# A change to a kernel

A Trainium2 kernel in raw Bass. Each change is traced through the code before it is run; then its result is given, and at the end why.

## The inputs

From the reference program:

~~~python
kernel_name = 'mk_xattn_ffn_d2_seqx_r4_1d689b'
~~~

The reference program's inputs, by name, type and shape:

~~~text
x: float32 [4, 1024, 256]
ctx_1024: float32 [4, 77, 256]
mask_BxSxS2_ff0: float32 [4, 1024, 77]
L0_xattn_Wq: float32 [256, 256]
L0_xattn_bq: float32 [256]
L0_xattn_Wk: float32 [256, 256]
L0_xattn_bk: float32 [256]
L0_xattn_Wv: float32 [256, 256]
L0_xattn_bv: float32 [256]
L0_xattn_Wo: float32 [256, 256]
L0_xattn_bo: float32 [256]
L0_ffn_proj_w: float32 [6, 256]
L0_ffn_anchors: float32 [6, 6]
L0_ffn_routing_temp: float32 []
L0_ffn_w1: float32 [6, 256, 128]
L0_ffn_w2: float32 [6, 128, 256]
L1_xattn_w_q: float32 [256, 256]
L1_xattn_w_kv: float32 [256, 32]
L1_xattn_w_concat: float32 [256, 256]
L1_ffn_w1: float32 [256, 1024]
L1_ffn_b1: float32 [1024]
L1_ffn_w2: float32 [1024, 256]
L1_ffn_b2: float32 [256]
~~~

## The kernel

This version passes the check below. Parts that the changes do not touch are left out, as marked.

~~~python
import concourse.bass as bass
from concourse import mybir
from contextlib import ExitStack
F32 = mybir.dt.float32
F32R = mybir.dt.float32r
I32 = mybir.dt.int32
I16 = mybir.dt.int16
U16 = mybir.dt.uint16
ALU = mybir.AluOpType
ACT = mybir.ActivationFunctionType
AX = mybir.AxisListType
B, S, D = 4, 1024, 256
T = 77
H, DH = 16, 16
P = 128
N = 512
NT = N // P
BLOCKS = B * S // N
C = D // P
HC = H // C
PAIRS = HC // 2
E, DE = 6, 128
F = 1024
FC = F // P
EPS = 1e-5
TO_256TH = 1.5 * 2.0 ** 15
SEGMENT = 0.25
FIXED_ONE = 2.0 ** 18
TO_FIXED = 1.5 * 2.0 ** 33
# ... lines 30 to 32 left out
BT = B * T
# ... lines 34 to 42 left out
        return self.nc.alloc_sbuf_tensor_at(name, shape, dt, offset=SBUF + offset)
class Norm:
# ... lines 45 to 88 left out
    def norm(self, act, n, tiles=range(NT)):
# ... lines 90 to 93 left out
        for t in tiles:
            last = self.nc.scalar.activation(self.xn[:, t:t + 1, first:], self.tile(n, t)[:, :, first:], ACT.Identity,
                                             bias=self.shift[:, t, :], scale=self.rstd[:, t, :])
# ... lines 97 to 101 left out
    def turn(self, pe, n, c, bank):
        pe.wait_ge(self.normed, n + 1)
        for t in range(NT):
            last = self.nc.tensor.transpose(bank[:, t * P:(t + 1) * P], self.xn[:, t, c * P:(c + 1) * P], self.ident[:, :])
# ... lines 106 to 109 left out
    def rest(self, dve, n, c, bank, xh, xl):
        dve.wait_ge(self.xh_ready, C * n + c + 1)
        self.nc.vector.tensor_tensor(xl[:, c, :], bank[:, :], xh[:, c, :].bitcast(F32), ALU.subtract).then_inc(self.xl_ready, 1)
    def project(self, out, wh, wl, cols, xh, xl, first=True):
        ops = [(w[:, c, cols], a[:, c, :]) for c in range(C) for w, a in ((wh, xh), (wl, xh), (wh, xl))]
        for k, (w, a) in enumerate(ops):
            last = self.nc.tensor.matmul(out, w, a, start=(first and k == 0), stop=(k == len(ops) - 1))
# ... lines 117 to 133 left out
class Attention:
# ... lines 135 to 175 left out
        self.added = sem("added")
# ... lines 177 to 235 left out
    def add_bias(self, pool, G):
        pool.wait_ge(self.norm.normed, G + 1)
        for k in range(2):
            start = G * NT + 2 * k
            tiles = self.norm.x[:, start:start + 2, :]
            self.nc.gpsimd.tensor_tensor(tiles, tiles, self.bo[:].unsqueeze(1).to_broadcast([P, 2, D]), ALU.add).then_inc(self.biased, 1)
            pool.wait_ge(self.biased, 2 * G + k + 1)
    def leading(self, act, G, c):
        act.wait_ge(self.q_done, C * G + c + 1)
        need(act, self.stacked[c], self.STACK_INC * G)
        if G < BLOCKS:
            self.nc.scalar.activation(self.qh[:, c, :], self.W[c][:, :], ACT.Identity,
                                      bias=self.cols[:, 0, c:c + 1]).then_inc(self.qh_ready, 1)
# ... lines 249 to 263 left out
    def rest(self, dve, G, c):
        dve.wait_ge(self.qh_ready, C * G + c + 1)
        need(dve, self.stacked[c], self.STACK_INC * G)
        if G < BLOCKS:
            self.nc.vector.scalar_tensor_tensor(self.ql[:, c, :], self.W[c][:, :], self.cols[:, 0, c:c + 1],
                                                self.qh[:, c, :].bitcast(F32), ALU.add, ALU.subtract).then_inc(self.ql_ready, 1)
        else:
            self.nc.vector.tensor_tensor(self.ql[:, c, :], self.W[c][:, :], self.qh[:, c, :].bitcast(F32),
                                         ALU.subtract).then_inc(self.ql_ready, 1)
    def take_maxima(self, dve, G, units, banks):
        for u in units:
            t, c, half = u // 4, u % 4 // 2, u % 2
# ... lines 276 to 296 left out
    def add(self, dve, G, k):
        dve.wait_ge(self.out_done, 2 * G + k + 1)
        if G < BLOCKS:
            dve.wait_ge(self.biased, 2 * G + k + 1)
        start = G % BLOCKS * NT + 2 * k
        tiles = self.norm.x[:, start:start + 2, :]
        self.nc.vector.tensor_tensor(tiles, tiles, self.W[k][:, :].rearrange("p (t d) -> p t d", t=2),
                                     ALU.add).then_inc(self.added, 1)
# ... lines 305 to 307 left out
    def max_unit(self, pe, layer, G, u, banks):
        t, c, half = u // 4, u % 4 // 2, u % 2
# ... lines 310 to 314 left out
        bank = banks[u % len(banks)][:, 0:4 * T]
        tile = slice(t * P, (t + 1) * P)
        keys = layer.kblk[:, c % layer.kc, self.batch(G), 4 * half:4 * half + 4, :]
        last = self.nc.tensor.matmul(bank, self.qh[:, c, tile], keys, start=True, stop=not layer.masked)
        if layer.masked:
            pe.wait_ge(self.mask_ready, 3 * G + 1)
            last = self.nc.tensor.matmul(bank, self.mh[:, tile], self.id5[:, 0:4 * T], start=False, stop=True)
        last.then_inc(self.max_scores, 1)
    def turn_maxima(self, pe, G, bank):
        pe.wait_ge(self.max_taken, 16 * (G + 1))
        for t in range(NT):
            last = self.nc.tensor.transpose(bank[0:H, t * P:(t + 1) * P], self.mx[:, t, :], self.norm.ident[:, :])
        last.then_inc(self.mt_done, 1)
    def score(self, pe, layer, G, i):
# ... lines 329 to 340 left out
        last = self.nc.tensor.matmul(out, layer.kst[rows, layer.stack(c * HC + 2 * k + par), b * T:(b + 1) * T],
                                     self.qst[rows, self.slot(G), c * PAIRS + k, :], start=True, stop=not layer.masked)
        if layer.masked:
            last = self.nc.tensor.matmul(out, self.id5[:, 4 * T:5 * T], self.mm[:, G % 2, :], start=False, stop=True)
        last.then_inc(self.scores, 1)
    def weigh(self, pe, layer, G, q):
# ... lines 347 to 349 left out
        for k in range(4):
            last = self.nc.tensor.matmul(self.U[32 * k:32 * k + 32, :],
# ... lines 352 to 354 left out
    def output(self, pe, layer, G, k):
        nc = self.nc
        pe.wait_ge(self.ol_ready, C * (G + 1))
        for t in range(2):
            tile = slice((2 * k + t) * P, (2 * k + t + 1) * P)
            for c in range(C):
                for a, w in ((self.oh, layer.woh), (self.oh, layer.wol), (self.ol, layer.woh)):
                    last = nc.tensor.matmul(self.W[k][:, t * D:(t + 1) * D], a[:, c, tile], w[:, c, :],
# ... lines 363 to 365 left out
class Experts:
    POOLED = (3, 5)
    R = 3
    def __init__(self, nc, sem, place, norm, ps, m):
        self.nc, self.norm = nc, norm
        self.HID, self.OUT, self.RZ, self.RD = ps[2:4], ps[4:6], ps[6], ps[7]
        self.w1h, self.w1l = place.at("ew1h", m["ew1h"], [P, C, E * DE], F32R), place.at("ew1l", m["ew1l"], [P, C, E * DE], F32R)
        self.w2raw = place.at("ew2raw", m["ew2raw"], [P, E, D], F32)
        self.w2h, self.w2l = place.at("ew2h", m["ew2h"], [P, E, D], F32R), place.at("ew2l", m["ew2l"], [P, E, D], F32R)
# ... lines 375 to 389 left out
        self.tempc, self.clip, self.half = small("tempc", [P, 1], F32), small("clip", [P, 1], F32), small("half", [P, 1], F32)
# ... lines 391 to 415 left out
        self.hid_done = sem("ehid_done")
# ... lines 417 to 420 left out
        self.added = sem("eadded")
# ... lines 422 to 457 left out
    def split_w2(self, dve):
        dve.wait_ge(self.w2_in, 16)
        self.nc.vector.tensor_copy(self.w2h[:], self.w2raw[:]).then_inc(self.w2h_ready, 1)
        dve.wait_ge(self.w2h_ready, 1)
        self.nc.vector.tensor_tensor(self.w2l[:], self.w2raw[:], self.w2h[:].bitcast(F32), ALU.subtract).then_inc(self.w2_ready, 1)
    def split_router(self, dve):
# ... lines 464 to 469 left out
        self.nc.vector.tensor_tensor(self.pl[:], self.projf[:], self.ph[:].bitcast(F32), ALU.subtract).then_inc(self.router_ready, 1)
    def router(self, dve, g):
        nc = self.nc
        dve.wait_ge(self.dot_done, g + 1)
        nc.vector.tensor_scalar(self.logit[:], self.RD[:, 0:NT * E].rearrange("p (t e) -> p t e", e=E), 6.0, self.half[:, 0:1],
                                ALU.subtract, ALU.mult).then_inc(self.logit_ready, 1)
# ... lines 476 to 490 left out
    def share(self, dve, g):
# ... lines 492 to 501 left out
        nc.vector.tensor_tensor(self.weight[:, g % 2, :, :], self.exs[:], self.rtotal[:].to_broadcast([P, NT, E]),
                                ALU.mult).then_inc(self.weight_ready, 1)
        dve.wait_ge(self.weight_ready, g + 1)
    def rest(self, dve, g, e):
        dve.wait_ge(self.hh_ready, E * g + e + 1)
        need(dve, self.out_done, 2 * (E * g + e - self.R + 1))
        self.nc.vector.tensor_tensor(self.hl[:, e % self.R, :], self.h[:, e % 2, :], self.hh[:, e % self.R, :].bitcast(F32),
                                     ALU.subtract).then_inc(self.hl_ready[0], 1)
    def add(self, dve, g, e):
        for k in range(2):
            dve.wait_ge(self.out_done, 2 * (E * g + e) + k + 1)
            need(dve, self.added, 2 * (E * g + e) + k - 1)
            for t in range(2):
                tile = self.norm.tile(g, 2 * k + t)
                part = self.OUT[k][:, t * D:(t + 1) * D].rearrange("p (t d) -> p t d", t=1)
                last = self.nc.vector.scalar_tensor_tensor(tile, part, self.weight[:, g % 2, 2 * k + t, e:e + 1], tile,
                                                           ALU.mult, ALU.add)
            last.then_inc(self.added, 1)
    def project(self, pe, g):
        pe.wait_ge(self.norm.xl_ready, C * (LN_EXP + g + 1))
        need(pe, self.q_ready, g)
        self.norm.project(self.RZ[0:E, :], self.ph, self.pl, slice(0, E), self.xh[g % 2], self.xl[g % 2]).then_inc(self.z_done, 1)
    def compare(self, pe, g):
        pe.wait_ge(self.q_ready, g + 1)
        need(pe, self.logit_ready, g)
        for t in range(NT):
            last = self.nc.tensor.matmul(self.RD[:, t * E:(t + 1) * E], self.q[:, t * P:(t + 1) * P], self.anchors[:, :],
                                         start=True, stop=True)
        last.then_inc(self.dot_done, 1)
    def hidden(self, pe, g, e):
        pe.wait_ge(self.norm.xl_ready, C * (LN_EXP + g + 1))
        need(pe, self.hh_ready, E * g + e - 1)
        self.norm.project(self.HID[e % 2][:, :], self.w1h, self.w1l, slice(e * DE, (e + 1) * DE), self.xh[g % 2],
                          self.xl[g % 2]).then_inc(self.hid_done, 1)
    def output(self, pe, g, e):
        self.wait_rest(pe, g, e)
        for k in range(2):
            need(pe, self.added, 2 * (E * g + e - 1) + k + 1)
            for t in range(2):
                tile = slice((2 * k + t) * P, (2 * k + t + 1) * P)
                for j, (a, w) in enumerate(((self.hh, self.w2h), (self.hh, self.w2l), (self.hl, self.w2h))):
                    last = self.nc.tensor.matmul(self.OUT[k][:, t * D:(t + 1) * D], a[:, e % self.R, tile], w[:, e, :],
                                                 start=(j == 0), stop=(j == 2))
            last.then_inc(self.out_done, 1)
class FeedForward:
    R = 4
    ON_DVE = (1, 4)
    def __init__(self, nc, sem, place, norm, ps, m):
        self.nc, self.norm = nc, norm
        self.LN, self.HID, self.OUT = ps[0], ps[2:4], ps[4:8]
        self.YR = [self.OUT[3]] * FC + [ps[1]] * ((BLOCKS - 1) * FC)
        self.w1h, self.w1l = place.at("fw1h", m["fw1h"], [P, C, F], F32R), place.at("fw1l", m["fw1l"], [P, C, F], F32R)
        self.w2h, self.w2l = place.at("fw2h", m["fw2h"], [P, FC, D], F32R), place.at("fw2l", m["fw2l"], [P, FC, D], F32R)
        self.rows = place.at("frows", m["frows"], [1, D], F32)
        self.row0 = place.at("frow0", m["frow0"], [P, F], F32)
        self.bias2 = place.at("fbias2", m["fbias2"], [P, 2, D], F32R)
        self.ones = place.at("fones", m["fones"], [P, N], F32R)
        self.segment = place.at("fsegment", m["fsegment"], [P, 1], F32)
        self.xh = [place.at(f"fxh{k}", m[f"fxh{k}"], [P, C, N], F32R) for k in range(2)]
        self.xl = [place.at(f"fxl{k}", m[f"fxl{k}"], [P, C, N], F32R) for k in range(2)]
        R = self.R
        fixed = place.at("ffixed", m["ffixed"], [P, R, N], I32)
        self.fixed = fixed
        self.halves = fixed[:].bitcast(I16).rearrange("p r (n k) -> p r n k", k=2)
        self.fractions = fixed[:].bitcast(U16).rearrange("p r (n k) -> p r n k", k=2)
        self.g0, self.g1 = place.at("fg0", m["fg0"], [P, R, N], F32), place.at("fg1", m["fg1"], [P, R, N], F32)
        self.rise, self.part = place.at("frise", m["frise"], [P, 2, N], F32), place.at("fpart", m["fpart"], [P, 2, N], F32)
        self.y = place.at("fy", m["fy"], [P, 2, N], F32)
        self.yh, self.yl = place.at("fyh", m["fyh"], [P, R, N], F32R), place.at("fyl", m["fyl"], [P, R, N], F32R)
# ... lines 571 to 583 left out
        self.hid_done = sem("fhid_done")
        self.fixed_ready = sem("ffixed_ready")
        self.g_ready = sem("fg_ready")
        self.rise_ready = sem("frise_ready")
        self.part_ready = sem("fpart_ready")
        self.y_ready = [sem(f"fy_ready{i}") for i in range(2)]
        self.yr_ready = sem("fyr_ready")
        self.yh_ready = sem("fyh_ready")
        self.yl_ready = sem("fyl_ready")
        self.used = sem("fused")
# ... lines 594 to 604 stand in the diff
        self.nc.gpsimd.tensor_tensor(self.rise[:, k % 2, :], self.g1[:, k % self.R, :], self.g0[:, k % self.R, :],
                                     ALU.subtract).then_inc(self.rise_ready, 1)
        pool.wait_ge(self.rise_ready, k + 1)
    def grow(self, pool, k):
        pool.wait_ge(self.part_ready, k + 1)
        need(pool, self.yr_ready, k - 1)
        self.nc.gpsimd.tensor_tensor(self.y[:, k % 2, :], self.part[:, k % 2, :], self.g0[:, k % self.R, :],
                                     ALU.add).then_inc(self.y_ready[0], 1)
        self.wait_y(pool, k)
    def gelus(self, act, k):
        act.wait_ge(self.fixed_ready, k + 1)
        self.wait_y(act, k - self.R)
        index = self.halves[:, k % self.R, :, 1]
        self.nc.scalar.activation(self.g0[:, k % self.R, :], index, ACT.Gelu, scale=SEGMENT)
        self.nc.scalar.activation(self.g1[:, k % self.R, :], index, ACT.Gelu, bias=self.segment[:, 0:1],
                                  scale=SEGMENT).then_inc(self.g_ready, 1)
    def leading(self, act, k):
        self.wait_y(act, k)
        need(act, self.yl_ready, k)
        self.nc.scalar.activation(self.YR[k][:, :], self.y[:, k % 2, :], ACT.Copy, bias=TO_256TH).then_inc(self.yr_ready, 1)
        act.wait_ge(self.yr_ready, k + 1)
# ... lines 626 to 633 stand in the diff
        dve.wait_ge(self.hid_done, k + 1)
        need(dve, self.part_ready, k - self.R + 1)
        need(dve, self.g_ready, k - self.R + 1)
        self.nc.vector.tensor_scalar(self.fixed[:, k % self.R, :], self.HID[k % 2][:, :], TO_FIXED, TO_FIXED, ALU.add,
                                     ALU.subtract).then_inc(self.fixed_ready, 1)
    def interpolate(self, dve, k):
        dve.wait_ge(self.rise_ready, k + 1)
        self.wait_y(dve, k - 2)
        self.nc.vector.scalar_tensor_tensor(self.part[:, k % 2, :], self.fractions[:, k % self.R, :, 0], 2.0 ** -16,
                                            self.rise[:, k % 2, :], ALU.mult, ALU.mult).then_inc(self.part_ready, 1)
    def finish(self, dve, k):
        dve.wait_ge(self.part_ready, k + 1)
        need(dve, self.yr_ready, k - 1)
        self.nc.vector.tensor_tensor(self.y[:, k % 2, :], self.part[:, k % 2, :], self.g0[:, k % self.R, :],
                                     ALU.add).then_inc(self.y_ready[1], 1)
    def rest(self, dve, k):
        dve.wait_ge(self.yh_ready, k + 1)
        need(dve, self.used, k - self.R + 1)
        self.nc.vector.scalar_tensor_tensor(self.yl[:, k % self.R, :], self.YR[k][:, :], TO_256TH,
                                            self.yh[:, k % self.R, :].bitcast(F32),
                                            ALU.subtract, ALU.subtract).then_inc(self.yl_ready, 1)
    def add(self, dve, g, k):
        dve.wait_ge(self.r_ready, 2 * g + k + 1)
        start = g * NT + 2 * k
        tiles = self.norm.x[:, start:start + 2, :]
        rounded = self.OUT[2 * (g % 2) + k][:, :].rearrange("p (t d) -> p t d", t=2)
        self.nc.vector.scalar_tensor_tensor(tiles, rounded, TO_256TH, tiles, ALU.subtract, ALU.add).then_inc(self.added, 1)
    def hidden(self, pe, k):
        g, c = divmod(k, FC)
        pe.wait_ge(self.norm.xl_ready, C * (LN_FFN + g + 1))
        need(pe, self.fixed_ready, k - 1)
        cols = slice(c * P, (c + 1) * P)
        self.norm.project(self.HID[k % 2][:, :], self.w1h, self.w1l, cols, self.xh[g % 2],
                          self.xl[g % 2]).then_inc(self.hid_done, 1)
    def output(self, pe, k):
        nc = self.nc
        g, c = divmod(k, FC)
        pe.wait_ge(self.yl_ready, k + 1)
        if c == 0:
            need(pe, self.added, 2 * (g - 1))
            for i in range(2):
                nc.tensor.matmul(self.OUT[2 * (g % 2) + i][:, :], self.ones[:, 0:P], self.bias2[:].rearrange("r k d -> r (k d)"),
                                 start=True, stop=False)
        for t in range(NT):
            for a, w in ((self.yh, self.w2h), (self.yh, self.w2l), (self.yl, self.w2h)):
                last = nc.tensor.matmul(self.OUT[2 * (g % 2) + t // 2][:, t % 2 * D:(t % 2 + 1) * D],
                                        a[:, k % self.R, t * P:(t + 1) * P], w[:, c, :], start=False,
                                        stop=(c == FC - 1 and t % 2 == 1 and a is self.yl))
        last.then_inc(self.used, 1)
# ... lines 683 to 702 left out
def build(nc, d, out):
    m, at0, at1 = memory_map()
    place = Places(nc)
    with ExitStack() as stack:
        def sem(n):
            return stack.enter_context(nc.semaphore(n))
# ... lines 709 to 718 left out
        ff = FeedForward(nc, sem, place, norm, ps, m)
# ... lines 720 to 747 left out
        FIRST_MAX = (ps[2], ps[3], ps[6], ps[7])
        FIRST_MAX1 = (ps[6], ps[7], ps[2], ps[3])
        with nc.Block() as block:
            @block.sync
            def _(sp):
# ... lines 753 to 763 left out
                for c in range(C):
                    for par in range(2):
                        for k, part in enumerate((l0.kh, l0.kl, l0.kh)):
                            sp.dma_start(l0.kst[32 * k + 16 * par:32 * k + 16 * par + 16, c * HC + par:(c + 1) * HC:2, :].bitcast(F32),
                                         part[64 * par:64 * par + 64, c, :].bitcast(F32)).then_inc(kst_in[c], 16)
# ... lines 769 to 773 left out
                for b in range(2, B):
                    tiles = slice(2 * b * NT, 2 * (b + 1) * NT)
                    sp.dma_start(x[:, tiles, :], d["x"][:, tiles, :]).then_inc(xr_in, 16)
# ... lines 777 to 804 left out
                for par in range(2):
                    for k, part in enumerate((l1.kh, l1.kl, l1.kh)):
                        sp.dma_start(l1.kst[32 * k + 16 * par:32 * k + 16 * par + 16, par, :].bitcast(F32),
                                     part[64 * par:64 * par + 64:4, 0, :].bitcast(F32)).then_inc(kst1_in, 16)
# ... lines 809 to 814 left out
                sp.wait_ge(ex.added, ALL_EXP)
                sp.dma_start(ff.row0[:], d["mlp_w1_0"].to_broadcast([P, F])).then_inc(ff.row0_in, 16)
                sp.dma_start(ff.rows[:], d["mlp_b2"]).then_inc(ff.rows_in, 16)
                for G in range(BLOCKS, 2 * BLOCKS):
                    n = G + 1
                    if n < 2 * BLOCKS:
                        for c in range(C):
                            att.stack_queries(sp, n, c)
                        att.stack_maxima(sp, n)
# ... lines 824 to 833 stand in the diff
                nc.gpsimd.memset(ones_row[:], 1.0).then_inc(cleared, 1)
                pool.wait_ge(cleared, 1)
                nc.gpsimd.memset(l0.vall[:], 0.0).then_inc(v_clear, 1)
                pool.wait_ge(v_clear, 1)
                nc.gpsimd.memset(l0.vall[0:T, :, :, DH:DH + 1], 1.0).then_inc(v_clear, 1)
                pool.wait_ge(v_clear, 2)
                norm.invert(pool, 0)
# ... lines 841 to 851 left out
                for head in range(H):
                    c, h = divmod(head, HC)
                    nc.gpsimd.tensor_tensor(l0.kblk[:, c, 1:B, h, :],
                                            l0.kh[:, c, T:BT].bitcast(F32).rearrange("p (b t) -> p b t", b=B - 1),
                                            hsel[:, h:h + 1].unsqueeze(2).to_broadcast([P, B - 1, T]), ALU.mult).then_inc(kblk_more, 1)
                    pool.wait_ge(kblk_more, head + 1)
                pool.wait_ge(woh_ready, 1)
                nc.gpsimd.tensor_tensor(l0.wol[:], wo0, l0.woh[:].bitcast(F32), ALU.subtract).then_inc(wol_ready, 1)
# ... lines 860 to 883 left out
                for g in range(BLOCKS):
# ... lines 885 to 888 left out
                    if g == 1:
                        pool.wait_ge(att.added, 2 * BLOCKS)
# ... lines 891 to 896 left out
                    if g == 2:
                        pool.wait_ge(kt1_ready, 2)
                        nc.gpsimd.tensor_tensor(l1.kl[:], l1.kt[:], l1.kh[:].bitcast(F32), ALU.subtract).then_inc(kl1_ready, 1)
                        pool.wait_ge(kl1_ready, 1)
                    if g == 4:
                        pool.wait_ge(wh1_ready, 1)
                        nc.gpsimd.tensor_tensor(l1.wql[:], wq1, l1.wqh[:].bitcast(F32), ALU.subtract).then_inc(wl1_ready, 1)
                        pool.wait_ge(wl1_ready, 1)
                    if g == 5:
                        pool.wait_ge(wh1_ready, 2)
                        nc.gpsimd.tensor_tensor(l1.wol[:], wo1, l1.woh[:].bitcast(F32), ALU.subtract).then_inc(wl1_ready, 1)
                        pool.wait_ge(wl1_ready, 2)
                pool.wait_ge(ex.added, ALL_EXP)
# ... lines 910 to 913 left out
                nc.gpsimd.memset(ff.segment[:], SEGMENT).then_inc(ff.cleared, 1)
                pool.wait_ge(ff.cleared, 3)
                for G in range(BLOCKS, 2 * BLOCKS):
                    norm.invert(pool, LN_ATT1 + G - BLOCKS + 2)
                    if G == BLOCKS:
                        pool.wait_ge(ff.w1_in, 16)
                        pool.wait_ge(ff.row0_in, 16)
                        for c in (1, 0):
                            nc.gpsimd.tensor_tensor(fw1[:, c, :], fw1[:, c, :], ff.row0[:], ALU.subtract).then_inc(ff.shifted, 1)
# ... lines 923 to 930 left out
                    if G in (BLOCKS + 1, BLOCKS + 2):
                        for c in range(C):
                            k = 2 * (G - BLOCKS - 1) + c
                            cols = slice(512 * (k % 2), 512 * (k % 2) + 512)
                            pool.wait_ge(ff.w1h_ready, k + 1)
                            nc.gpsimd.tensor_tensor(ff.w1l[:, k // 2, cols], fw1[:, k // 2, cols], ff.w1h[:, k // 2, cols].bitcast(F32),
                                                    ALU.subtract).then_inc(ff.w1_ready, 1)
                            pool.wait_ge(ff.w1_ready, k + 1)
                    if G in (BLOCKS + 4, BLOCKS + 5):
                        for c in range(C):
                            k = 2 * (G - BLOCKS - 4) + c
                            part = slice(2 * k, 2 * k + 2)
                            pool.wait_ge(ff.w2h_ready, k + 1)
                            nc.gpsimd.tensor_tensor(ff.w2l[:, part, :], fw2[:, part, :], ff.w2h[:, part, :].bitcast(F32),
                                                    ALU.subtract).then_inc(ff.w2_ready, 1)
                            pool.wait_ge(ff.w2_ready, k + 1)
                for c in range(C):
# ... lines 948 to 960 stand in the diff
                act.dma_start(ctx[:], rows_of(d["ctx"])).then_inc(k_in, 16)
                act.dma_start(hsel[:], d["headsel"]).then_inc(k_in, 16)
                act.dma_start(att.cols[:], d["cols"]).then_inc(k_in, 16)
                act.dma_start(wv0, rows_of(d["wv0"])).then_inc(vo_in, 16)
                act.dma_start(rows[:], d["rows"]).then_inc(vo_in, 16)
                act.dma_start(wo0, rows_of(d["wo0"])).then_inc(vo_in, 16)
                act.dma_start(msel[:], d["minus"]).then_inc(vo_in, 16)
                act.dma_start(att.bo[:], d["bo"].to_broadcast([P, D])).then_inc(att.bo_in, 16)
                act.wait_ge(q_in, 32)
                nc.scalar.activation(l0.wqh[:], wq0, ACT.Copy).then_inc(wqh_ready, 1)
                norm.norm(act, 0)
                act.wait_ge(c_in, 32)
                nc.scalar.activation(att.id5[:], id5f[:], ACT.Copy).then_inc(id5_ready, 1)
# ... lines 974 to 977 left out
                for par in range(2):
                    nc.scalar.activation(l0.kst[96:P, par::2, :].rearrange("p h (b t) -> p h b t", t=T),
                                         klowf[96:P, par, :].unsqueeze(1).unsqueeze(1).to_broadcast([32, HC, B, T]),
                                         ACT.Copy).then_inc(kst_const, 1)
# ... lines 982 to 984 left out
                for k in range(2):
                    act.wait_ge(v_done, k + 1)
                    nc.scalar.activation(l0.vall[0:T, 2 * k:2 * k + 2, :, 0:DH],
                                         att.SC[k][0:T, :].rearrange("t (b h d) -> t b h d", b=2, d=DH), ACT.Copy).then_inc(v_ready, 1)
# ... lines 989 to 991 left out
                nc.scalar.activation(l0.woh[:], wo0, ACT.Copy).then_inc(woh_ready, 1)
# ... lines 993 to 1018 left out
                for g in range(BLOCKS):
                    nm = LN_EXP + g + 1
                    for e in range(E):
# ... lines 1022 to 1029 left out
                        if g == 2 and e == 4:
                            act.wait_ge(k1_done, 1)
                            act.wait_ge(l1_clear, 3)
                            nc.scalar.activation(l1.kt[:, 0, :], ex.RD[:, 64:64 + BT], ACT.Copy, scale=DH ** -0.5).then_inc(kt1_ready, 1)
                            nc.scalar.activation(l1.kh[:, 0, :], ex.RD[:, 64:64 + BT], ACT.Copy, scale=DH ** -0.5).then_inc(kt1_ready, 1)
                            nc.scalar.activation(l1.vall[0:T, :, 0, 0:DH],
                                                 ex.RD[0:T, 384:384 + B * DH].rearrange("t (b d) -> t b d", d=DH),
                                                 ACT.Copy).then_inc(kv1_taken, 1)
                            act.wait_ge(kt1_ready, 2)
                        if g == 3 and e in (1, 2, 3, 4):
                            for h in (2 * (e - 1), 2 * (e - 1) + 1):
                                nc.scalar.activation(l1.kblk[:, 0, :, h, :], l1.kh[:, 0, :].bitcast(F32).rearrange("p (b t) -> p b t", t=T),
                                                     ACT.Copy, scale=hsel[:, h:h + 1]).then_inc(kblk1_ready, 1)
                        if g == 4 and e == 0:
                            act.wait_ge(l1_in, 64)
                            nc.scalar.activation(l1.wqh[:], wq1, ACT.Copy).then_inc(wh1_ready, 1)
                        if g == 4 and e == 4:
                            nc.scalar.activation(l1.woh[:], wo1, ACT.Copy).then_inc(wh1_ready, 1)
                        if g == 5 and e == 4:
                            for par in range(2):
                                rows_at = l1.kst[96:98, par, :]
                                nc.scalar.activation(rows_at, rows_at.bitcast(F32), ACT.Identity,
                                                     bias=msel[96:98, par:par + 1]).then_inc(kst1_const, 1)
# ... lines 1053 to 1058 left out
                for G in range(BLOCKS, 2 * BLOCKS):
                    p, n, nm = G - 1, G + 1, LN_ATT1 + G - BLOCKS + 2
                    for h in range(H):
# ... lines 1062 to 1077 left out
                        if G in (BLOCKS + 1, BLOCKS + 2) and h in (7, 14):
                            k = 2 * (G - BLOCKS - 1) + h // 14
                            if k == 0:
                                act.wait_ge(ff.shifted, 2)
                                act.wait_ge(ex.added, ALL_EXP)
                            part = (slice(None), k // 2, slice(512 * (k % 2), 512 * (k % 2) + 512))
                            nc.scalar.activation(fw1[part], fw1[part], ACT.Copy, scale=FIXED_ONE).then_inc(ff.w1s_ready, 1)
                            act.wait_ge(ff.w1s_ready, k + 1)
                            nc.scalar.activation(ff.w1h[part], fw1[part], ACT.Copy).then_inc(ff.w1h_ready, 1)
                        if G in (BLOCKS + 4, BLOCKS + 5) and h in (7, 14):
# ... lines 1088 to 1090 left out
                            part = slice(2 * k, 2 * k + 2)
                            nc.scalar.activation(ff.w2h[:, part, :], fw2[:, part, :], ACT.Copy).then_inc(ff.w2h_ready, 1)
                att.lead_quotient(act, 2 * BLOCKS - 1, 0)
                act.wait_ge(ff.cleared, 3)
                ff.gelus(act, 0)
                att.lead_quotient(act, 2 * BLOCKS - 1, 1)
                for k in range(BLOCKS * FC):
                    g, c = divmod(k, FC)
                    if c in (4 if g == 0 else 2, 6) and k != 6 and g + 1 < BLOCKS:
# ... lines 1100 to 1106 stand in the diff
                    if c == FC - 2 and g + 2 < BLOCKS:
                        norm.norm(act, LN_FFN + g + 2, range(0, 2))
                    if k == 6:
                        norm.lead(act, LN_FFN + 1, 1, ff.LN, ff.xh[1])
                    if k > 3:
                        ff.leading(act, k - 3)
                    if k < 2:
                        norm.norm(act, LN_FFN + 1, range(2 * k, 2 * k + 2))
                    elif c == 0 and g + 1 < BLOCKS:
# ... lines 1116 to 1123 stand in the diff
                nc.vector.memset(l0.kst[0:96, :, :].bitcast(F32), 0.0).then_inc(kst_clear, 1)
                dve.wait_ge(x0_in, 16)
                norm.moments(dve, 0)
                dve.wait_ge(wqh_ready, 1)
                nc.vector.tensor_tensor(l0.wql[:], wq0, l0.wqh[:].bitcast(F32), ALU.subtract).then_inc(wql_ready, 1)
                dve.wait_ge(k_in, 64)
                for c in range(C):
                    dve.wait_ge(k_done, c + 1)
                    nc.vector.tensor_scalar(l0.kt[:, c, :], FIRST_MAX[2 + c][:, 0:BT], att.cols[:, 1, c:c + 1], DH ** -0.5,
                                            ALU.add, ALU.mult).then_inc(kt_chain, 1)
# ... lines 1134 to 1136 left out
                for c in range(C):
                    norm.rest(dve, 0, c, att.W[c], att.xh, att.xl)
                nc.vector.tensor_tensor(l0.kl[:], l0.kt[:], l0.kh[:].bitcast(F32), ALU.subtract).then_inc(kt_ready, 1)
                for c in range(C):
                    for h in range(HC):
                        last = nc.vector.tensor_scalar(l0.kblk[:, c, 0, h, :], l0.kh[:, c, 0:T].bitcast(F32), hsel[:, h:h + 1], None,
                                                       ALU.mult)
                last.then_inc(kblk_ready, 1)
                for c in range(C):
                    att.rest(dve, 0, c)
# ... lines 1147 to 1149 left out
                for c in range(C):
                    norm.rest(dve, 1, c, att.W[c], att.xh, att.xl)
                for G in range(BLOCKS):
# ... lines 1153 to 1157 left out
                    if nm >= BLOCKS:
                        dve.wait_ge(att.added, 2 * (nm - BLOCKS + 1))
                    norm.moments(dve, nm)
                    if n < BLOCKS:
                        for c in range(C):
                            att.rest(dve, n, c)
# ... lines 1164 to 1206 left out
                for g in range(BLOCKS):
                    nm = LN_EXP + g + 1
                    for e in range(E):
# ... lines 1210 to 1222 left out
                        if e == 5:
                            if g + 2 >= BLOCKS:
                                dve.wait_ge(ex.added, 2 * E * (g + 3 - BLOCKS))
                            else:
                                dve.wait_ge(att.added, 2 * (g + 3))
# ... lines 1228 to 1236 left out
                for G in range(BLOCKS, 2 * BLOCKS):
                    p, n, nm = G - 1, G + 1, LN_ATT1 + G - BLOCKS + 2
                    if nm < LN_FFN:
                        dve.wait_ge(ex.added, 2 * E * (nm - LN_ATT1 + 1))
                    else:
                        dve.wait_ge(att.added, 2 * (BLOCKS + nm - LN_FFN + 1))
# ... lines 1243 to 1262 left out
                    if p >= BLOCKS:
                        for k in range(C):
                            att.add(dve, p, k)
                    if n < 2 * BLOCKS:
                        att.take_maxima(dve, n, range(14, 16), att.X)
                    if G == BLOCKS + 3:
# ... lines 1269 to 1273 left out
                        for k in range(2):
                            last = nc.vector.tensor_tensor(ff.bias2[32:33, k, :], ff.rows[:], ff.bias2[0:1, k, :].bitcast(F32),
                                                           ALU.subtract)
                        last.then_inc(ff.b_ready, 1)
# ... lines 1278 to 1280 left out
                    if nm <= LN_FFN:
                        for c in range(C):
                            norm.rest(dve, nm, c, att.W[c], att.xh if nm < LN_FFN else ff.xh[0], att.xl if nm < LN_FFN else ff.xl[0])
                    att.unfold(dve, G, 2)
                    if n == 2 * BLOCKS:
                        for k in range(2):
                            ff.early(dve, k)
                att.unfold(dve, 2 * BLOCKS - 1, 3)
                att.divide(dve, 2 * BLOCKS - 1, 1)
                att.fold(dve, 2 * BLOCKS - 1, 1)
                for k in range(BLOCKS * FC):
                    g, c = divmod(k, FC)
                    if k >= 2 and c in ((4, 6) if g == 0 else (2, 6)):
# ... lines 1294 to 1300 stand in the diff
                    if c in (5 if g == 0 else 2, 7) and g + 1 < BLOCKS:
                        norm.rest(dve, LN_FFN + g + 1, c // 6, ff.LN, ff.xh[(g + 1) % 2], ff.xl[(g + 1) % 2])
                    if c == 1 and g > 1:
                        ff.add(dve, g - 2, 1)
                    if k >= 2 and c not in ((4, 6) if g == 0 else (2, 6)):
                        ff.interpolate(dve, k - 2)
                    if c == 0 and g > 1:
                        ff.add(dve, g - 2, 0)
                    if c == 6:
                        ff.finish(dve, k - 2)
                    if k == 2:
                        for i in range(2):
                            att.add(dve, 2 * BLOCKS - 1, i)
                    if k > 4:
                        ff.rest(dve, k - 4)
                    if c == 3 and g > 0:
                        ff.finish(dve, k - 2)
# ... lines 1318 to 1332 stand in the diff
            def _(pe):
                pe.wait_ge(k_in, 64)
                for c in range(C):
                    for k in range(C):
                        last = nc.tensor.matmul(FIRST_MAX[2 + c][:, 0:BT], wk0[:, k, c * P:(c + 1) * P], ctx[:, k, :],
                                                start=(k == 0), stop=(k == C - 1))
                    last.then_inc(k_done, 1)
                pe.wait_ge(q_in, 32)
# ... lines 1341 to 1352 left out
                for b in range(B):
                    bank = att.SC[b // 2][0:T, D * (b % 2):D * (b % 2) + D]
                    for k in range(C):
                        nc.tensor.matmul(bank, ctx[:, k, b * T:(b + 1) * T], wv0[:, k, :], start=(k == 0), stop=False)
                    last = nc.tensor.matmul(bank, ones_row[:, :], rows[:], start=False, stop=True)
                    if b % 2:
                        last.then_inc(v_done, 1)
# ... lines 1360 to 1365 left out
                for G in range(BLOCKS):
                    p, n, nm = G - 1, G + 1, G + 2
                    for i in range(H):
# ... lines 1369 to 1402 left out
                        if i == 12:
                            if n < BLOCKS:
                                att.turn_maxima(pe, n, att.X[0])
                            for c in range(C):
                                if nm <= BLOCKS:
                                    if p >= 0:
                                        pe.wait_ge(att.added, 2 * p + c + 1)
# ... lines 1410 to 1427 left out
                for k in range(2):
                    pe.wait_ge(att.added, 2 * (BLOCKS - 2) + k + 1)
                    att.output(pe, l0, BLOCKS - 1, k)
                pe.wait_ge(ex.w2_ready, 1)
                for g in range(BLOCKS):
                    nm = LN_EXP + g + 1
                    for e in range(E):
# ... lines 1435 to 1444 left out
                        if e in (2, 3):
                            if g == 0:
                                pe.wait_ge(att.added, 2 * (BLOCKS - 1) + e - 1)
# ... lines 1448 to 1450 left out
                        if g == 2 and e == 1:
# ... lines 1452 to 1455 left out
                            for b in range(B):
                                for k in range(C):
                                    last = nc.tensor.matmul(ex.RD[0:T, 384 + b * DH:384 + (b + 1) * DH], ctx[:, k, b * T:(b + 1) * T],
                                                            wv1[:, k, :], start=(k == 0), stop=(k == C - 1))
                            last.then_inc(k1_done, 1)
# ... lines 1461 to 1478 left out
                for G in range(BLOCKS, 2 * BLOCKS):
                    p, n, nm = G - 1, G + 1, LN_ATT1 + G - BLOCKS + 2
                    for i in range(H):
                        if G == BLOCKS and i == 1:
                            pe.wait_ge(ex.added, ALL_EXP)
# ... lines 1484 to 1509 left out
                        if i in (12, 13) and nm <= LN_FFN:
                            if p >= BLOCKS:
                                pe.wait_ge(att.added, 2 * p + i - 11)
# ... lines 1513 to 1524 left out
                for k in range(BLOCKS * FC):
                    g, c = divmod(k, FC)
# ... lines 1527 to 1530 left out
                    if k == 3:
                        for i in range(2):
                            pe.wait_ge(att.added, 2 * (2 * BLOCKS - 2) + i + 1)
# ... lines 1534 to 1536 left out
                        pe.wait_ge(ff.w2_ready, 4)
                        ff.output(pe, 0)
                    if c >= 2 and k > 6:
                        ff.output(pe, k - 6)
                    if c == (3 if g == 0 else 2) and g + 1 < BLOCKS:
                        if g == 0:
                            pe.wait_ge(att.added, 4 * BLOCKS)
                        norm.turn(pe, LN_FFN + g + 1, 0, ff.LN)
# ... lines 1545 to 1552 stand in the diff
    import numpy as np
    import concourse.bacc as bacc
    from concourse.bass_utils import run_bass_kernel_spmd
    def arr(a):
        return np.ascontiguousarray(np.asarray(a))
    partition = np.arange(P)
    row, pair = partition // PAIRS, partition % PAIRS
    feature = np.concatenate([c * P + (2 * pair + row // DH) * DH + row % DH for c in range(C)])
# ... lines 1561 to 1568 left out
    both = np.eye(P, T, dtype=np.float32)
    both[T:SPLIT, LOW:T] = np.eye(T - LOW, dtype=np.float32)
    w1 = np.asarray(L1_ffn_w1)
    arrays = {
        "x": arr(np.asarray(x).reshape(BLOCKS * NT, P, D).transpose(1, 0, 2)),
        "ctx": arr(np.asarray(ctx_1024).reshape(BT, D).T),
# ... lines 1575 to 1581 left out
        "rows": arr(L0_xattn_bv).reshape(1, D), "bo": arr(L0_xattn_bo).reshape(1, D),
# ... lines 1583 to 1586 left out
        "moe_w1": arr(np.asarray(L0_ffn_w1).transpose(1, 0, 2).reshape(D, E * DE)),
# ... lines 1588 to 1591 left out
        "mlp_w2": arr(np.asarray(L1_ffn_w2).reshape(FC, P, D).transpose(1, 0, 2)), "mlp_b2": arr(L1_ffn_b2).reshape(1, D),
# ... lines 1593 to 1600 left out
~~~

## The check

Each version is built for the chip and then run in the instruction-level simulator with its race detector on. The run must end, and the outputs must be finite and agree with the reference within bounds. A version can fail by a data race, a semaphore race, a deadlock, NaN or inf, wrong values, a read of memory that it has not written, or a refusal by the build. The simulator fills memory that was never written with NaN and refuses most reads of bytes that still belong to an earlier tile.

## Change 1, to the kernel above

~~~diff
--- before.py
+++ after.py
@@ -594,11 +594,73 @@
         self.r_ready = sem("fr_ready")
         self.added = sem("fadded")
         self.stored = sem("fstored")
+        self.tail = {name: sem("ftail_" + name) for name in ("fixed", "g", "rise", "part", "y", "yr", "yh", "yl", "used")}
     def wait_y(self, eng, k):
         if k >= 0:
             g, c = divmod(k, FC)
             mine = [j for j in range(FC) if (j in self.ON_DVE) == (c in self.ON_DVE)]
             eng.wait_ge(self.y_ready[c in self.ON_DVE], len(mine) * g + mine.index(c) + 1)
+    def half(self, tile, h):
+        k = BLOCKS * FC - 1
+        return tile[:, k % tile.shape[1], h * (N // 2):(h + 1) * (N // 2)]
+    def early_half(self, dve, h):
+        k = BLOCKS * FC - 1
+        dve.wait_ge(self.hid_done, k + 1)
+        dve.wait_ge(self.part_ready, k - self.R + 1)
+        dve.wait_ge(self.g_ready, k - self.R + 1)
+        self.nc.vector.tensor_scalar(self.half(self.fixed, h), self.HID[k % 2][:, h * (N // 2):(h + 1) * (N // 2)], TO_FIXED, TO_FIXED,
+                                     ALU.add, ALU.subtract).then_inc(self.tail["fixed"], 1)
+    def gelus_half(self, act, h):
+        k = BLOCKS * FC - 1
+        act.wait_ge(self.tail["fixed"], h + 1)
+        self.wait_y(act, k - self.R)
+        index = self.halves[:, k % self.R, h * (N // 2):(h + 1) * (N // 2), 1]
+        self.nc.scalar.activation(self.half(self.g0, h), index, ACT.Gelu, scale=SEGMENT)
+        self.nc.scalar.activation(self.half(self.g1, h), index, ACT.Gelu, bias=self.segment[:, 0:1],
+                                  scale=SEGMENT).then_inc(self.tail["g"], 1)
+    def climb_half(self, dve, h):
+        dve.wait_ge(self.tail["g"], h + 1)
+        dve.wait_ge(self.part_ready, BLOCKS * FC - 2)
+        self.nc.vector.tensor_tensor(self.half(self.rise, h), self.half(self.g1, h), self.half(self.g0, h),
+                                     ALU.subtract).then_inc(self.tail["rise"], 1)
+    def interpolate_half(self, dve, h):
+        k = BLOCKS * FC - 1
+        dve.wait_ge(self.tail["rise"], h + 1)
+        self.wait_y(dve, k - 2)
+        fraction = self.fractions[:, k % self.R, h * (N // 2):(h + 1) * (N // 2), 0]
+        self.nc.vector.scalar_tensor_tensor(self.half(self.part, h), fraction, 2.0 ** -16, self.half(self.rise, h), ALU.mult,
+                                            ALU.mult).then_inc(self.tail["part"], 1)
+    def finish_half(self, dve, h):
+        dve.wait_ge(self.tail["part"], h + 1)
+        dve.wait_ge(self.yr_ready, BLOCKS * FC - 2)
+        self.nc.vector.tensor_tensor(self.half(self.y, h), self.half(self.part, h), self.half(self.g0, h),
+                                     ALU.add).then_inc(self.tail["y"], 1)
+    def leading_half(self, act, h):
+        k = BLOCKS * FC - 1
+        bank = (self.YR[k], self.LN)[h][:, 0:N // 2]
+        act.wait_ge(self.tail["y"], h + 1)
+        act.wait_ge(self.yl_ready, k)
+        self.nc.scalar.activation(bank, self.half(self.y, h), ACT.Copy, bias=TO_256TH).then_inc(self.tail["yr"], 1)
+        act.wait_ge(self.tail["yr"], h + 1)
+        act.wait_ge(self.used, k - self.R + 1)
+        self.nc.scalar.activation(self.half(self.yh, h), bank, ACT.Copy, bias=-TO_256TH).then_inc(self.tail["yh"], 1)
+    def rest_half(self, dve, h):
+        k = BLOCKS * FC - 1
+        dve.wait_ge(self.tail["yh"], h + 1)
+        dve.wait_ge(self.used, k - self.R + 1)
+        self.nc.vector.scalar_tensor_tensor(self.half(self.yl, h), (self.YR[k], self.LN)[h][:, 0:N // 2], TO_256TH,
+                                            self.half(self.yh, h).bitcast(F32), ALU.subtract,
+                                            ALU.subtract).then_inc(self.tail["yl"], 1)
+    def output_half(self, pe, h):
+        k = BLOCKS * FC - 1
+        g, c = divmod(k, FC)
+        pe.wait_ge(self.tail["yl"], h + 1)
+        for t in (2 * h, 2 * h + 1):
+            for a, w in ((self.yh, self.w2h), (self.yh, self.w2l), (self.yl, self.w2h)):
+                last = self.nc.tensor.matmul(self.OUT[2 * (g % 2) + h][:, t % 2 * D:(t % 2 + 1) * D],
+                                             a[:, k % self.R, t * P:(t + 1) * P], w[:, c, :], start=False,
+                                             stop=(t % 2 == 1 and a is self.yl))
+        last.then_inc(self.tail["used"], 1)
     def climb(self, pool, k):
         pool.wait_ge(self.g_ready, k + 1)
         need(pool, self.part_ready, k - 1)
@@ -626,8 +688,10 @@
         need(act, self.used, k - self.R + 1)
         self.nc.scalar.activation(self.yh[:, k % self.R, :], self.YR[k][:, :], ACT.Copy, bias=-TO_256TH).then_inc(self.yh_ready, 1)
     def round_output(self, act, g):
-        act.wait_ge(self.used, FC * (g + 1))
+        act.wait_ge(self.used, min(FC * (g + 1), BLOCKS * FC - 1))
         for k in range(2):
+            if g == BLOCKS - 1:
+                act.wait_ge(self.tail["used"], k + 1)
             bank = self.OUT[2 * (g % 2) + k]
             self.nc.scalar.activation(bank[:, :], bank[:, :], ACT.Copy, bias=TO_256TH).then_inc(self.r_ready, 1)
     def early(self, dve, k):
@@ -824,10 +888,14 @@
                     if G == BLOCKS + 3:
                         sp.wait_ge(ff.w1_ready, 4)
                         sp.dma_start(fw2, d["mlp_w2"]).then_inc(ff.w2_in, 16)
-                for g in range(BLOCKS):
+                for g in range(BLOCKS - 1):
                     sp.wait_ge(ff.added, 2 * (g + 1))
                     sp.dma_start(out[:, g * NT:(g + 1) * NT, :], x[:, g * NT:(g + 1) * NT, :]).then_inc(ff.stored, 16)
-                sp.wait_ge(ff.stored, 16 * BLOCKS)
+                for k in range(2):
+                    tiles = slice((BLOCKS - 1) * NT + 2 * k, (BLOCKS - 1) * NT + 2 * k + 2)
+                    sp.wait_ge(ff.added, 2 * (BLOCKS - 1) + k + 1)
+                    sp.dma_start(out[:, tiles, :], x[:, tiles, :]).then_inc(ff.stored, 16)
+                sp.wait_ge(ff.stored, 16 * (BLOCKS + 1))
             @block.gpsimd
             def _(pool):
                 norm.constants(pool)
@@ -948,13 +1016,12 @@
                     att.rest_quotient(pool, 2 * BLOCKS - 1, c)
                 for k in range(BLOCKS * FC):
                     g, c = divmod(k, FC)
-                    ff.climb(pool, k)
+                    if k < BLOCKS * FC - 1:
+                        ff.climb(pool, k)
                     if k > 0 and (k - 1) % FC not in ff.ON_DVE:
                         ff.grow(pool, k - 1)
                     if c == 4 and g + 2 < BLOCKS:
                         norm.invert(pool, LN_FFN + g + 2)
-                if FC - 1 not in ff.ON_DVE:
-                    ff.grow(pool, BLOCKS * FC - 1)
             @block.scalar
             def _(act):
                 act.dma_start(wk0, rows_of(d["wk0"])).then_inc(k_in, 16)
@@ -1100,7 +1167,10 @@
                         norm.lead(act, LN_FFN + g + 1, c // 6, ff.LN, ff.xh[(g + 1) % 2])
                     if k == 3:
                         ff.leading(act, 0)
-                    if k > 0:
+                    if k == BLOCKS * FC - 1:
+                        for h in range(2):
+                            ff.gelus_half(act, h)
+                    elif k > 0:
                         ff.gelus(act, k)
                     if k == FC + 3:
                         act.wait_ge(att.added, 4 * BLOCKS)
@@ -1116,8 +1186,10 @@
                         norm.norm(act, LN_FFN + g + 1, range(2, NT))
                     if c == FC - 1 and g > 0:
                         ff.round_output(act, g - 1)
-                for k in range(BLOCKS * FC - 3, BLOCKS * FC):
+                for k in range(BLOCKS * FC - 3, BLOCKS * FC - 1):
                     ff.leading(act, k)
+                for h in range(2):
+                    ff.leading_half(act, h)
                 ff.round_output(act, BLOCKS - 1)
             @block.vector
             def _(dve):
@@ -1294,7 +1366,10 @@
                         ff.interpolate(dve, k - 2)
                     if k == 4:
                         ff.rest(dve, 0)
-                    if k >= 2:
+                    if k == BLOCKS * FC - 1:
+                        for h in range(2):
+                            ff.early_half(dve, h)
+                    elif k >= 2:
                         ff.early(dve, k)
                     if k == 4:
                         ff.finish(dve, 1)
@@ -1318,15 +1393,20 @@
                     if c == 1 and g + 2 < BLOCKS:
                         dve.wait_ge(att.added, 2 * (BLOCKS + g + 3))
                         norm.moments(dve, LN_FFN + g + 2)
-                for k in range(BLOCKS * FC - 4, BLOCKS * FC):
-                    if k < BLOCKS * FC - 2:
-                        ff.interpolate(dve, k + 2)
-                    ff.rest(dve, k)
-                    if k < BLOCKS * FC - 2 and (k + 2) % FC in ff.ON_DVE:
-                        ff.finish(dve, k + 2)
-                    if k == BLOCKS * FC - 2:
-                        for i in range(2):
-                            ff.add(dve, BLOCKS - 2, i)
+                ff.interpolate(dve, BLOCKS * FC - 2)
+                ff.rest(dve, BLOCKS * FC - 4)
+                for h in range(2):
+                    ff.climb_half(dve, h)
+                for h in range(2):
+                    ff.interpolate_half(dve, h)
+                ff.rest(dve, BLOCKS * FC - 3)
+                for h in range(2):
+                    ff.finish_half(dve, h)
+                for i in range(2):
+                    ff.add(dve, BLOCKS - 2, i)
+                ff.rest(dve, BLOCKS * FC - 2)
+                for h in range(2):
+                    ff.rest_half(dve, h)
                 for i in range(2):
                     ff.add(dve, BLOCKS - 1, i)
             @block.tensor
@@ -1545,8 +1625,10 @@
                     if c == 5 and g + 1 < BLOCKS:
                         pe.wait_ge(norm.xl_ready, C * (LN_FFN + g + 1) + 1)
                         norm.turn(pe, LN_FFN + g + 1, 1, ff.LN)
-                for k in range(BLOCKS * FC - 6, BLOCKS * FC):
+                for k in range(BLOCKS * FC - 6, BLOCKS * FC - 1):
                     ff.output(pe, k)
+                for h in range(2):
+                    ff.output_half(pe, h)
 def kernel(x, ctx_1024, mask_BxSxS2_ff0, L0_xattn_Wq, L0_xattn_bq, L0_xattn_Wk, L0_xattn_bk, L0_xattn_Wv, L0_xattn_bv,
            L0_xattn_Wo, L0_xattn_bo, L0_ffn_proj_w, L0_ffn_anchors, L0_ffn_routing_temp, L0_ffn_w1, L0_ffn_w2,
            L1_xattn_w_q, L1_xattn_w_kv, L1_xattn_w_concat, L1_ffn_w1, L1_ffn_b1, L1_ffn_w2, L1_ffn_b2):
~~~

### Trace

1. The hunks in order.
 - FeedForward gains nine semaphores `ftail_*` and half-width methods for k = 63: `fixed`, `g0`, `g1`, `rise`, `part`, `y`, `yh`, `yl`, banks HID[1], YR[63], LN and OUT[2..3].
 - `round_output` caps its `used` wait and adds `tail["used"]` for the last block.
 - SP splits the last store in two and ends on `stored` 16*9.
 - Pool drops climb(63) and grow(63).
 - ScalarE calls `gelus_half` at k = 63 and `leading_half` at the end.
 - VectorE calls `early_half` at k = 63 and gets a rewritten tail.
 - PE ends with output(62), then `output_half` twice.

2. Constants and slots. BLOCKS = 8, FC = 8, so the last k is 63, g = 7, c = 7. `half` takes `k % tile.shape[1]`: for `[P, R, N]` tiles 63 % 4 = 3, for `rise`, `part` and `y` 63 % 2 = 1, the slots of the full-width code. Columns are 0:256 and 256:512. All three kinds of tile are [P, slots, N], and `self.fixed` is kept as the tensor. The arithmetic operands keep dtype and start partition and only get narrower.

3. Does `early_half` overwrite live data? It waits `hid_done` 64, `part_ready` 60 and `g_ready` 60. Slot 3 of `fixed` was read by gelus(59) and interpolate(59), whose increments are exactly those. At VectorE k = 62, c = 6, interpolate(60) has been issued, so 60 is reachable. hidden(63) needs `fixed_ready` 62, given by early(61). `fixed_ready` now ends at 63; no remaining wait asks for 64. Closed.

4. `gelus_half`: `tail["fixed"]` h+1, then `wait_y(59)`. c = 3 is not in ON_DVE (1, 4), so this is Pool's `y_ready[0]` at 6*7+2+1 = 45, from grow(59) in Pool's k = 60. That read g0 slot 3; climb(59), earlier on Pool and waited for, read g1 slot 3. The g0 write has no increment, but the g1 write behind it does. The Trainium skill's page "PSUM — Partial Sum Buffer" states that ScalarE's queue is strict FIFO, so g1's completion increment stands behind g0.

5. `climb_half` now runs on VectorE and writes `rise` slot 1. Its last reader is interpolate(61), which gives `part_ready` 62 = BLOCKS*FC-2, the value waited for. It was issued in the k = 63 iteration (c = 7 is outside (2, 6)). Its previous writer, Pool's climb(61), was awaited by interpolate(61). The g inputs come behind `tail["g"]`. Both Pool instructions for 63 are gone, so no second writer remains.

6. `interpolate_half` waits `tail["rise"]` h+1 and `wait_y(61)`: `y_ready[0]` >= 42+3+1 = 46. grow(61) is in Pool's k = 62 and needs `part_ready` 62 and `yr_ready` 60, from leading(59) at ScalarE's k = 62. `part` slot 1 is then free. The fractions reach VectorE through `tail["fixed"]`, then ScalarE, then `tail["g"]`, so this read is ordered after its own engine's write.

7. `finish_half`: `tail["part"]` h+1 and `yr_ready` 62. The first activation of leading(61) read `y` slot 1 and raises 62. Can this wait cycle? leading(61) needs `y_ready` for 61 and `yl_ready` 61 from rest(60), which stands before `climb_half`. ScalarE reaches it after `gelus_half`, leading(60) and round_output(6). Those need both early halves, `yl_ready` 60 from rest(59) in the k = 63 iteration, and `used` 56. All are earlier, so there is no cycle.

8. VectorE tail: interpolate(62) awaits climb(62) and finish(60), both issued at k = 62. rest(61) needs `yh_ready` 62. add(6) needs `r_ready` 13 and 14 from round_output(6), which ScalarE issues before leading(61). rest(62) needs leading(62), which takes grow(62), kept in Pool's k = 63, and `yl_ready` 62 from rest(61). The order in VectorE is valid. The removed loop held interpolate(62), interpolate(63), rest 60 to 63 and add(6); each has a counterpart.

9. `leading_half` banks: h = 0 uses ps[1], h = 1 uses ps[0]. Does ps[1] get overwritten while rest(62) reads? `yl_ready` >= 63 is raised by rest(62), so no. Could ScalarE write ps[0] over live norm data? The last norm use has g = 6; norm.rest at k = 55 raises `xl_ready`, hidden(56) waits for it, and `hid_done` then gates VectorE's early and all later tail semaphores. This closes. rest_half(0) may read ps[1] while ScalarE works in ps[0]: distinct banks, so the collision rule of "PSUM — Partial Sum Buffer" is kept. This explains the separate bank.

10. `yh` and `yl` slot 3: last read by output(59), which raises `used` 60 = 63-4+1; both methods wait for it. output(59) needs only `yl_ready` 60. ScalarE waits for `tail["yr"]` before it reads the bank back, as rounding requires.

11. `output_half`: h = 0 takes t = 0, 1 into OUT[2]; h = 1 takes t = 2, 3 into OUT[3], since g % 2 = 1. Columns t*128 match halves 0:256 and 256:512. `start=False` continues the bias group opened at c = 0; stop falls on t = 1 and t = 3 with yl. `tail["yl"]` carries yh too, since `rest_half` awaited `tail["yh"]`.

12. `round_output(7)`: `min(64, 63)` = 63, reached by output(62). Is half 0 included? `tail["used"]` 1 covers all writes to ps[6]; PE may then write ps[7] while ScalarE rounds ps[6]. The second trip waits for 2 before ps[7]. For g = 6 the cap gives 56, unchanged. add(7, k) awaits `r_ready` 15 and 16.

13. Stores: seven full ones, then tiles 28:30 after `added` 15 and 30:32 after 16. The in-flight DMA reads tiles disjoint from the second add. Nine DMAs give 144 = 16*9, and only the total is used, which covers the completion rule in the skill's "DMA: Bandwidth & Descriptors".

14. Semaphores: every tail name has one incrementing engine and ends at 2. The total cannot be formed, as many declarations are left out. SBUF does not grow.

15. Weighing: slots, banks, counts and both ends of every wait agree. The riskiest new access is ScalarE's write to LN (ps[0]); `act.wait_ge(self.tail["y"], h + 1)`, behind the VectorE chain of step 9, orders it. The forecast is a pass, with the unseen semaphore total the small remaining doubt.

Verdict before the run: it passes the check (chance of passing: 90 in 100).

### Result

The version passed the check.

## Why change 1 passed

A near version failed with a data race:

~~~text
PsumBankConflict: PSUM bank conflict (core 0): DVE READ(bank1) and the earlier Activation WRITE(bank1) both use PSUM bank 1, partitions 0-31, and nothing orders them: the earlier instruction is Activation instruction #949 and engine DVE is only synchronized with Activation instructions through #948.
Prior Instruction I-3695 : ACT Activation wait:S[fyl_ready]>=63 out=[dt.float32@bank1_set+256:[[512, 128], [1, 256]]] in=[dt.float32@fy_157_set+768:[[1024, 128], [1, 256]], 49152, 1, 0] func=ActivationFunctionType.Copy  update:S[ftail_yr]++1
[cut]
~~~

From that version to this one:

~~~diff
--- before.py
+++ after.py
@@ -638,5 +638,5 @@
     def leading_half(self, act, h):
         k = BLOCKS * FC - 1
-        bank = self.YR[k][:, h * (N // 2):(h + 1) * (N // 2)]
+        bank = (self.YR[k], self.LN)[h][:, 0:N // 2]
         act.wait_ge(self.tail["y"], h + 1)
         act.wait_ge(self.yl_ready, k)
@@ -649,5 +649,5 @@
         dve.wait_ge(self.tail["yh"], h + 1)
         dve.wait_ge(self.used, k - self.R + 1)
-        self.nc.vector.scalar_tensor_tensor(self.half(self.yl, h), self.YR[k][:, h * (N // 2):(h + 1) * (N // 2)], TO_256TH,
+        self.nc.vector.scalar_tensor_tensor(self.half(self.yl, h), (self.YR[k], self.LN)[h][:, 0:N // 2], TO_256TH,
                                             self.half(self.yh, h).bitcast(F32), ALU.subtract,
                                             ALU.subtract).then_inc(self.tail["yl"], 1)
~~~

The easiest place to break was PSUM during the last two halves. After the first `yh` half raises `tail["yh"]` to 1, VectorE may run `rest_half(0)`, which reads the rounded half from `self.YR[k]`. ScalarE meanwhile goes on to `leading_half(1)`, whose first write waits only for `tail["y"]` 2 and `yl_ready` 63. Neither depends on `rest_half(0)`.

The near version put both halves in one bank. Its message names Activation I-3695, the write to bank1 at +256 waiting for `fyl_ready` >= 63: `leading_half(1)`. It is Activation #949, while VectorE had synchronized only through #948. The VectorE reader is cut off; it is likely `rest_half(0)`. The columns are disjoint, but the message objects to the shared bank. The skill page "PSUM — Partial Sum Buffer" gives the rule for the chip too: two engines must be kept apart by bank × quadrant, not by address.

Here `bank = (self.YR[k], self.LN)[h][:, 0:N // 2]` puts half 1 in ps[0], and `rest_half` reads by the same expression. ps[0] is free: its last norm reader, `norm.rest` at k = 55, precedes hidden(56), and `early_half` waits for `hid_done` 64. For ps[1], `yl_ready` 63 puts rest(62) before either half's write. A chip run of this version is not run.

The trace in hindsight. The forecast was right. Step 9 decided it: it saw `rest_half(0)` beside ScalarE's write, gave the separate bank as the protection, and showed that LN was no longer in use. Step 15 ranked LN's old data as the riskiest access; the near run shows that the sharper risk was two halves in one bank.

Step 7 is false in "and `used` 56": round_output(6) waits for 56, but leading(60), in the same group, needs 60-4+1 = 57. output(56) at PE's k = 62 supplies it, so no cycle follows.

Step 14 left the semaphore total open because declarations are left out; the pass settles that the build accepts it.

To carry over. When a PSUM stage shared by two engines is split into halves that overlap in time, check that the writer's next half and the reader's current half are in different banks or quadrants, or ordered by a wait; disjoint columns of one bank and quadrant do not suffice. Check also that the borrowed bank's last reader comes before the new write.
